# A change to a kernel

A Trainium2 kernel in raw Bass. Each change is traced through the code before it is run; then its result is given, and at the end why.

## The kernel

This version passes the check below. Parts that the changes do not touch are left out, as marked.

~~~python
import numpy as np
import concourse.bass as bass
from concourse import mybir
from concourse.bass import ds
from contextlib import ExitStack
F32 = mybir.dt.float32
F16 = mybir.dt.float16
I32 = mybir.dt.int32
U32 = mybir.dt.uint32
ALU = mybir.AluOpType
ACT = mybir.ActivationFunctionType
AX = mybir.AxisListType
def early_fusion_layer(nc: bass.Bass, x, txt, w_emb, b_emb, pos, cls, w_qkv, b_qkv, gate_w, gate_bias,
                       w1, w2, w3, w1s, w2s, w3s, out):
    NS, CH, IMG, _ = x.shape
    NW, D = txt.shape[1], txt.shape[2]
    PATCH = 16
    SIDE = IMG // PATCH
    NP = SIDE * SIDE
    T = NP + 1 + NW
    NE, _, FI = w1.shape
    TOPK = 2
    DM, DT = 128, D - 128
    KC = CH * PATCH * PATCH // 128
    IC = FI // 128
    EPS = 1e-5
    SCALE = float(D) ** -0.5
    LIMIT = 10.0
    SILU_LIMIT = float(LIMIT / (1.0 + np.exp(-LIMIT)))
    G = 4
# ... lines 31 to 45 stand in the diff
            return ctx.enter_context(nc.sbuf_tensor(name, shape, dt))
        def sem(name):
            return ctx.enter_context(nc.semaphore(name))
# ... lines 49 to 53 left out
        ident16 = sb("ident16", [128, 128], F16)
        before = sb("before", [128, 128], F16)
# ... lines 56 to 58 left out
        logits = sb("logits", [128, NS * NE])
        mhalf = sb("mhalf", [128, G])
# ... lines 61 to 67 stand in the diff
            words = cols if dt != F16 else (cols + 1) // 2
            ap = arena[:, at:at + words]
            assert at + words <= ARENA, (at, words, ARENA)
            return (ap if dt == F32 else ap.bitcast(dt)), at + words
# ... lines 72 to 115 left out
        EQ = 8
# ... lines 117 to 122 left out
        zrow = emb[:, e0 + 5 * D:e0 + 6 * D].bitcast(F16)
        e0 += 6 * D
# ... lines 125 to 154 stand in the diff
            a, o = carve(o, NR)
            rt.append(a)
        best, o = carve(o, 8 * NS)
        best = best.rearrange("p (k t) -> p k t", k=8)
        mask16, o = carve(o, NR, F16)
        small, o = carve(o, 6 * NE)
# ... lines 161 to 175 stand in the diff
        const_ready = sem("const_ready")
        wemb_in, x_in0, x_in1, pos_in, txt_in, wq_in, gate_in = map(
            sem, ("wemb_in", "x_in0", "x_in1", "pos_in", "txt_in", "wq_in", "gate_in"))
        cls_sum, cls_row, pos_sum = sem("cls_sum"), sem("cls_row"), sem("pos_sum")
        x_patch = sem("x_patch")
        patch_t, patch_a, patch_v = sem("patch_t"), sem("patch_a"), sem("patch_v")
        emb_done, tok_a, tok_v = sem("emb_done"), sem("tok_a"), sem("tok_v")
        tok_t, tok_h = sem("tok_t"), sem("tok_h")
# ... lines 184 to 191 left out
        vc_full, vc_free = sem("vc_full"), sem("vc_free")
        s_full, max_ready, exp_done = sem("s_full"), sem("max_ready"), sem("exp_done")
        hi_ready, lo_ready, rows_out = sem("hi_ready"), sem("lo_ready"), [sem("rows_out0"), sem("rows_out1")]
        zero_out, idz_out = sem("zero_out"), sem("idz_out")
        e_abs, e_exp, mask_ready, rank_done, slots_ready, btab_ready = map(
            sem, ("e_abs", "e_exp", "mask_ready", "rank_done", "slots_ready", "btab_ready"))
        btab_shared = sem("btab_shared")
        ids_out, ids_in = sem("ids_out"), sem("ids_in")
# ... lines 200 to 214 stand in the diff
        UCOLS = [2 * FI, 2 * FI, IC * D]
        SHARED_W = [w1s, w3s, w2s]
        ROUTED_W = [w1, w3, w2]
# ... lines 218 to 226 left out
        for g in range(NG + 2):
            if g + 1 < NG:
                TR += [("xm", g + 1), ("xt", g + 1)]
            if 0 <= g - 1 < NG:
                TR += [("p", g - 1)]
# ... lines 232 to 237 stand in the diff
                VC += [("v", g, 0), ("v", g, 1)]
# ... lines 239 to 244 stand in the diff
        def _(sp):
            def load_unit(u):
# ... lines 247 to 249 left out
                src = SHARED_W[m] if e == NE else ROUTED_W[m][e]
                done = stage_in[u % 2]
# ... lines 252 to 276 left out
            for k in range(2):
                b1 = b_qkv[k * D:(k + 1) * D].rearrange("(p a) -> p a", a=1)
                sp.dma_start(bq[:, 2 * k:2 * k + 1], b1[0:DM, :]).then_inc(wq_in, 16)
                sp.dma_start(bq[0:DT, 2 * k + 1:2 * k + 2], b1[DM:D, :]).then_inc(wq_in, 16)
            sp.dma_start(gw_m, gate_w[0:DM, :]).then_inc(gate_in, 16)
            sp.dma_start(gw_t[0:DT, :], gate_w[DM:D, :]).then_inc(gate_in, 16)
            sp.dma_start(gbias[0:T, :], gate_bias.partition_broadcast(T)).then_inc(gate_in, 16)
            sp.wait_ge(cls_sum, 1)
# ... lines 285 to 300 stand in the diff
                if g < NG:
# ... lines 302 to 304 left out
                if g >= 2:
# ... lines 306 to 372 stand in the diff
                eng.wait_ge(patch_t, NPT // 2)
            P = SIDE * HALF
# ... lines 375 to 377 left out
        def _(pool):
            IO = bass.IndirectOffsetOnAxis
            links = [0]
            def link(ins):
                links[0] += 1
                ins.then_inc(pool_link, 1)
                pool.wait_ge(pool_link, links[0])
# ... lines 385 to 388 left out
            for m in (identf, ident16):
                pool.affine_select(out=m[:, :], in_=m[:, :], compare_op=ALU.not_equal, fill=1.0, base=0,
                                   pattern=[[-1, 128]], channel_multiplier=1).then_inc(const_ready, 1)
            pool.memset(zrow[:, :], 0.0).then_inc(const_ready, 1)
            pool.affine_select(out=before[:, :], in_=ones16[:, :], compare_op=ALU.is_gt, fill=0.0, base=0,
                               pattern=[[1, 128]], channel_multiplier=-1).then_inc(const_ready, 1)
            pool.memset(mhalf[:, :], -0.5).then_inc(const_ready, 1)
            pool.iota(rankof[:, :], pattern=[[-1, NE]], base=NE, channel_multiplier=0,
# ... lines 397 to 403 stand in the diff
            def unit_max(u):
# ... lines 405 to 421 left out
            for g in range(NG + 2):
# ... lines 423 to 433 left out
                if g >= 2:
                    pool.wait_ge(hi_ready, g - 1)
                    pool.tensor_tensor(rows[0:T, :, D:2 * D], xs[0:T, g % 2, :, :], rows[0:T, :, 0:D],
                                       ALU.subtract).then_inc(lo_ready, 1)
            pool.wait_ge(slots_ready, 1)
# ... lines 439 to 494 stand in the diff
        @block.scalar
        def _(act):
            def unit_hi(u):
# ... lines 498 to 500 left out
                at = w_at(e, m)
                act.activation(W16[:, at:at + n], stage[:, u % 2, 0:n], ACT.Copy,
                               scale=wscale[:, 3 * e + m:3 * e + m + 1]).then_inc(w_hi, 1)
# ... lines 504 to 544 left out
            for g in range(NG + 2):
# ... lines 546 to 582 left out
                if g >= 2:
                    bank = use_ready(act, "sm", g - 2)
                    act.activation(xsT[:, 0, :], banks[:, bank, 0:G * T], ACT.Copy).then_inc(tr_free, 1)
                    bank = use_ready(act, "st", g - 2)
                    act.activation(xsT[0:DT, 1, :], banks[0:DT, bank, 0:G * T], ACT.Copy).then_inc(tr_free, 1)
                    bank = use_ready(act, "gate", g - 2)
                    act.activation(logits[0:T, (g - 2) * G * NE:(g - 1) * G * NE], banks[0:T, bank, 0:G * NE],
                                   ACT.Copy, scale=1.0 / XSC).then_inc(tr_free, 1)
            act.wait_ge(e_abs, 1)
            act.activation(rt[1][0:T, :], rt[0][0:T, :], ACT.Exp).then_inc(e_exp, 1)
# ... lines 593 to 642 stand in the diff
            pe.wait_ge(const_ready, 1)
            def patch_transposes(f):
                pe.wait_ge(x_patch, CH * (f + 1))
                for n in range(f * 2 * KC, (f + 1) * 2 * KC):
# ... lines 647 to 649 left out
                    for w in range(3):
                        mm = pe.transpose(banks[:, n % 2, w * SIDE * HALF:(w + 1) * SIDE * HALF],
# ... lines 652 to 714 left out
            for g in range(NG + 2):
# ... lines 716 to 756 left out
                if g >= 2:
# ... lines 758 to 762 left out
                    for s in range(G):
                        cols = slice(s * T, (s + 1) * T)
                        dst = banks[0:T, bank, s * NE:(s + 1) * NE]
                        pe.matmul(dst, xsT[:, 0, cols], gw_m, start=True, stop=False)
                        mm = pe.matmul(dst, xsT[0:DT, 1, cols], gw_t[0:DT, :], start=False, stop=True)
                    mm.then_inc(tr_full, 1)
            pe.wait_ge(mask_ready, 1)
            pe.matmul(banks[0:T, 4, 0:NR], before[0:T, 0:T], mask16[0:T, :], start=True, stop=True)
# ... lines 771 to 799 stand in the diff
                        lo = W16[:, ds(at + 2 * FI, 128)]
                        pe.matmul(dst, hi, xT[:, q, 0, :], start=True, stop=False)
                        pe.matmul(dst, hi, xT[:, q, 1, :], start=False, stop=False)
                        pe.matmul(dst, lo, xT[:, q, 0, :], start=False, stop=False)
# ... lines 804 to 836 stand in the diff
            pe.wait_ge(w_lo, NU)
# ... lines 838 to 859 stand in the diff
            def link(ins):
                links[0] += 1
                ins.then_inc(dve_link, 1)
                dve.wait_ge(dve_link, links[0])
# ... lines 864 to 1054 left out
            def over_t(a, n=T):
                return a[0:n, :].unsqueeze(1).to_broadcast([n, NS, NE])
# ... lines 1057 to 1062 stand in the diff
                link(dve.tensor_tensor(tmp, biased, over_e(best[:, 0, :]), ALU.is_equal))
                link(dve.tensor_tensor(tmp, tmp, over_t(rankof), ALU.mult))
# ... lines 1065 to 1068 left out
                if k == 0:
                    link(dve.scalar_tensor_tensor(biased, pick, -3e38, biased, ALU.mult, ALU.add))
            link(dve.tensor_tensor(best[R, 4, :], best[R, 2, :], best[R, 3, :], ALU.add))
# ... lines 1072 to 1078 stand in the diff
            link(dve.tensor_copy(a, banks[:, 5, 0:NR]))
            n = 1
            while n < NS:
                dve.tensor_copy(b[:, 0:n * NE], a[:, 0:n * NE])
                link(dve.tensor_tensor(b[:, n * NE:], a[:, n * NE:], a[:, 0:(NS - n) * NE], ALU.add))
                a, b = b, a
# ... lines 1085 to 1092 stand in the diff
            while n < NE:
                dve.tensor_copy(c1[:, 0:n], c0[:, 0:n])
                link(dve.tensor_tensor(c1[:, n:], c0[:, n:], c0[:, 0:NE - n], ALU.add))
# ... lines 1096 to 1113 stand in the diff
                                              ALU.is_ge, ALU.add))
            dve.tensor_copy(btab[:, PA:PA + PR], blk[:, 0, :])
            link(dve.memset(bscale[:, :, PA:PA + PR], 0.0))
            for e in range(NE):
                link(dve.tensor_scalar(blk[:, 1, :], blk[:, 0, :], float(e), None, ALU.is_equal))
                for k in range(5):
                    row = bscale[:, k, PA:PA + PR]
# ... lines 1121 to 1178 stand in the diff
        'L0_ffn_w1s', 'L0_ffn_w2s', 'L0_ffn_w3s']
def kernel(**inputs):
# ... lines 1181 to 1186 left out
    for name in _INS:
        a = _np.ascontiguousarray(inputs[name])
        arrays[f"in_{name}"] = a
        args.append(nc.dram_tensor(f"in_{name}", a.shape, _mybir.dt.from_np(a.dtype), kind="ExternalInput").ap())
# ... lines 1191 to 1193 left out
    args.append(nc.dram_tensor("out", (b, tokens, d), _mybir.dt.float32, kind="ExternalOutput").ap())
# ... lines 1195 to 1197 left out
~~~

## The check

Each version is built for the chip and then run in the instruction-level simulator with its race detector on. The run must end, and the outputs must be finite and agree with the reference within bounds. A version can fail by a data race, a semaphore race, a deadlock, NaN or inf, wrong values, a read of memory that it has not written, or a refusal by the build. The simulator fills memory that was never written with NaN and refuses most reads of bytes that still belong to an earlier tile. The race detector takes semaphore waits and drains, with what follows from them, as order. Queue order serves between TensorE's matmuls and transposes, except in the row-tile case below; on another engine it does not order a compute instruction's write after an earlier compute instruction's read, whatever the distance. It also counts as data races, when nothing orders them, two engines on one PSUM bank and 32-partition quadrant, reads included; two matmuls from different row tiles of one tiling mode into one bank and quadrant; and two Pool instructions in which different Q7 cores both read or both write the same 16 partitions, the cores being counted from each operand's start partition. A wait on an engine's compute instruction covers its earlier compute instructions. Most reads of SBUF or PSUM bytes last written under another tensor's name are refused, padding included.

## Change 1, to the kernel above

~~~diff
--- before.py
+++ after.py
@@ -31,15 +31,19 @@
     NG = NS // G
     XSC = 2.0 ** 11
     HSC = 2.0 ** 9
+    BW, SUB = 256, 2
     HALF = NS // 2
-    PA = -(-HALF * T // 128)
-    PR = (NS * T * TOPK + NE * 127) // 128
-    NPOS = PA + PR + PA
-    GAP = PA * 128 - HALF * T
-    xrows = nc.dram_tensor("xrows", [2 * PA * 128, 2 * D], F16).ap()
-    yshared = nc.dram_tensor("yshared", [2 * PA * 128, D], F32).ap()
-    yrouted = nc.dram_tensor("yrouted", [PR * 128, D], F32).ap()
-    slot_token = nc.dram_tensor("slot_token", [128 * PR, 1], I32).ap()
+    NTOK = NS * T
+    PS = -(-NTOK // BW)
+    PA = 8
+    PB = PS - PA
+    PR = (NTOK * TOPK + NE * (BW - 1)) // BW
+    NPOS = PS + PR
+    NSUB = PR * SUB
+    xrows = nc.dram_tensor("xrows", [PS * BW, 2 * D], F16).ap()
+    yshared = nc.dram_tensor("yshared", [PS * BW, D], F32).ap()
+    yrouted = nc.dram_tensor("yrouted", [PR * BW, D], F32).ap()
+    slot_table = nc.dram_tensor("slot_table", [128 * NSUB, 2], I32).ap()
     ctx = ExitStack()
     with ctx:
         def sb(name, shape, dt=F32):
@@ -61,7 +65,8 @@
         gbias = sb("gbias", [128, NE])
         btab = sb("btab", [128, NPOS + 2], I32)
         bscale = sb("bscale", [128, 5, NPOS + 2])
-        token_slot = sb("token_slot", [128, NS], I32)
+        yscale = sb("yscale", [128, NPOS, SUB])
+        pairs = sb("pairs", [128, NS, TOPK, 2])
         ARENA = 13200
         arena = sb("arena", [128, ARENA])
         def carve(at, cols, dt=F32):
@@ -125,30 +130,27 @@
         xpatch = emb[:, e0:e0 + CH * PATCH * IMG].rearrange("p (c w v) -> p c w v", c=CH, w=SIDE)
         assert e0 + CH * PATCH * IMG <= (NE * WE - EMB) // 2
         o = 0
-        xrow, o = carve(o, 2 * 2 * D, F16)
-        xT, o = carve(o, 2 * 4 * 128, F16)
-        HC = IC // 2
-        HW_ = HC * 128
+        xrow, o = carve(o, 2 * SUB * 2 * D, F16)
+        xT, o = carve(o, 2 * 4 * BW, F16)
+        ND = 3
+        HC = IC // ND
+        HW_ = HC * BW
         act_s, o = carve(o, 2 * HW_)
-        act_t, o = carve(o, 2 * HW_)
         act_h, o = carve(o, 2 * HW_)
-        hhi, o = carve(o, 4 * HW_, F16)
-        hlo, o = carve(o, 4 * HW_, F16)
-        ysb, o = carve(o, 2 * D)
-        yin, o = carve(o, 4 * 3 * D)
-        gidx, o = carve(o, 2)
-        tidx, o = carve(o, 8)
-        xrow = xrow.rearrange("p (r c) -> p r c", r=2)
+        hhi, o = carve(o, ND * HW_, F16)
+        hlo, o = carve(o, ND * HW_, F16)
+        ysb, o = carve(o, 2 * SUB * D)
+        yin, o = carve(o, 2 * G * D)
+        gidx, o = carve(o, 2 * SUB)
+        xrow = xrow.rearrange("p (r s c) -> p r s c", r=2, s=SUB)
         xT = xT.rearrange("p (r k c) -> p r k c", r=2, k=4)
         act_s = act_s.rearrange("p (r c) -> p r c", r=2)
-        act_t = act_t.rearrange("p (r c) -> p r c", r=2)
         act_h = act_h.rearrange("p (r c) -> p r c", r=2)
-        hhi = hhi.rearrange("p (q r c) -> p q r c", q=2, r=2)
-        hlo = hlo.rearrange("p (q r c) -> p q r c", q=2, r=2)
-        ysb = ysb.rearrange("p (r c) -> p r c", r=2)
-        yin = yin.rearrange("p (t k d) -> p t k d", t=4, k=3)
+        hhi = hhi.rearrange("p (r c) -> p r c", r=ND)
+        hlo = hlo.rearrange("p (r c) -> p r c", r=ND)
+        ysb = ysb.rearrange("p (r s d) -> p r s d", r=2, s=SUB)
+        yin = yin.rearrange("p (r g d) -> p r g d", r=2, g=G)
         gidx = gidx.bitcast(U32)
-        tidx = tidx.bitcast(U32)
         NR = NS * NE
         rt = []
         for _ in range(7):
@@ -161,15 +163,14 @@
         small = small.rearrange("p (k e) -> p k e", k=6)
         blk, o = carve(o, 2 * PR)
         blk = blk.rearrange("p (k b) -> p k b", k=2)
-        ids, o = carve(o, PR)
-        ids = ids.bitcast(I32)
+        ids, o = carve(o, 2 * NSUB)
+        ids = ids.rearrange("p (b k) -> p b k", k=2)
         slots, o = carve(o, 2 * NS)
         slots = slots.bitcast(I32).rearrange("p (k t) -> p k t", k=2)
         pidx, o = carve(o, 2 * NS)
         pidx = pidx.bitcast(I32).rearrange("p (k t) -> p k t", k=2)
         tmpi, o = carve(o, 2 * NS)
         tmpi = tmpi.bitcast(I32).rearrange("p (k t) -> p k t", k=2)
-        wts = sb("wts", [128, 2, NS])
         rankof = sb("rankof", [128, NE])
         iotab = sb("iotab", [128, PR])
         banks = ctx.enter_context(nc.psum_tensor("banks", [128, 8, 512], F32))
@@ -200,15 +201,14 @@
         xrow_in = [sem("xrow_in0"), sem("xrow_in1")]
         xrow_got = [sem("xrow_got0"), sem("xrow_got1")]
         xt_full, xt_ready = sem("xt_full"), sem("xt_ready")
-        gu_full, g_used, u_used = sem("gu_full"), sem("g_used"), sem("u_used")
+        gu_full = sem("gu_full")
         silu_ready, clamp_ready, hid_ready = sem("silu_ready"), sem("clamp_ready"), sem("hid_ready")
         hhi_ready, hlo_ready = sem("hhi_ready"), sem("hlo_ready")
         y_full, y_ready = sem("y_full"), sem("y_ready")
         y_out = [sem("y_out0"), sem("y_out1")]
-        gidx_ready, tidx_ready = sem("gidx_ready"), sem("tidx_ready")
-        yin_in = [sem(f"yin_in{k}") for k in range(4)]
-        yin_got = [sem(f"yin_got{k}") for k in range(4)]
-        ysum1, ysum2, tile_done = sem("ysum1"), sem("ysum2"), sem("tile_done")
+        gidx_ready, yscale_ready = sem("gidx_ready"), sem("yscale_ready")
+        yin_in = [sem("yin_in0"), sem("yin_in1")]
+        shared_added, first_added, second_added = sem("shared_added"), sem("first_added"), sem("second_added")
         out_done = sem("out_done")
         UNITS = [(e, m) for e in [NE] + list(range(NE)) for m in range(3)]
         NU = len(UNITS)
@@ -232,6 +232,8 @@
             if 0 <= g - 2 < NG:
                 TR += [("sm", g - 2), ("st", g - 2), ("gate", g - 2)]
         TRNO = {u: n for n, u in enumerate(TR)}
+        def n_of(c, r):
+            return ND * c + r
         VC = []
         for g in range(NG + 1):
             if g < NG:
@@ -239,6 +241,12 @@
             if g >= 1:
                 VC += [("c", g - 1, 0), ("c", g - 1, 1)]
         VCNO = {u: n for n, u in enumerate(VC)}
+        LOADS_AT = {}
+        for j in range(2, NG):
+            last = -(-(j + 1) * G * T // BW) - 1
+            LOADS_AT.setdefault(max(last, PA - 1) + PR if last >= PA else PA + PR - 2, []).append(j)
+        ADD_AT = {j: c + 2 for c, js in LOADS_AT.items() for j in js}
+        ZERO_DMAS = -(-(PS * BW - NTOK) // 128)
         NPT = 2 * KC * 2
         block = ctx.enter_context(nc.Block())
         @block.sync
@@ -285,16 +293,17 @@
             sp.dma_start(h[NP:NP + 1, :, :], row0[0:1, 2 * D:3 * D].unsqueeze(1).to_broadcast([1, NS, D])
                          ).then_inc(cls_row, 16)
             sp.wait_ge(const_ready, 3)
-            sp.dma_start(xrows[HALF * T:PA * 128, :], zrow[0:GAP, :]).then_inc(zero_out, 16)
-            sp.dma_start(xrows[PA * 128 + HALF * T:2 * PA * 128, :], zrow[0:GAP, :]).then_inc(zero_out, 16)
-            sp.dma_start(slot_token.rearrange("(p b) a -> p (b a)", p=128), zrow[:, 0:2 * PR].bitcast(I32)
+            for at in range(NTOK, PS * BW, 128):
+                n = min(128, PS * BW - at)
+                sp.dma_start(xrows[at:at + n, :], zrow[0:n, :]).then_inc(zero_out, 16)
+            sp.dma_start(slot_table.rearrange("(p b) a -> p (b a)", p=128), zrow[:, 0:4 * NSUB].bitcast(I32)
                          ).then_inc(idz_out, 16)
             for u in range(2, UNITS_EMB + 1):
                 load_unit(u)
             def store_rows(g):
                 sp.wait_ge(hi_ready, g + 1)
                 sp.wait_ge(lo_ready, g + 1)
-                at = g * G * T + (GAP if g >= NG // 2 else 0)
+                at = g * G * T
                 sp.dma_start(xrows[at:at + G * T, :].rearrange("(g t) d -> t g d", g=G), rows[0:T, :, :]
                              ).then_inc(rows_out[g % 2], 16)
             for g in range(NG + 2):
@@ -306,67 +315,62 @@
                     store_rows(g - 2)
             for k in range(2):
                 sp.wait_ge(rows_out[k], 16 * (NG // 2))
-            sp.wait_ge(zero_out, 32)
+            sp.wait_ge(zero_out, 16 * ZERO_DMAS)
             def load_rows(c, i=0):
                 if c >= 2:
                     sp.wait_ge(xt_full, c - 1 + 2 * i)
-                sp.dma_start(xrow[:, c % 2, :], xrows[ds((c + 2 * i) * 128, 128), :]).then_inc(xrow_in[c % 2], 16)
+                at = (c - (PR if c >= PA else 0) + 2 * i) * BW
+                sp.dma_start(xrow[:, c % 2, :, :], xrows[ds(at, BW), :].rearrange("(s p) d -> p s d", s=SUB)
+                             ).then_inc(xrow_in[c % 2], 16)
             def store_y(c, i=0):
-                sp.wait_ge(y_ready, c + 1 + 2 * i)
+                sp.wait_ge(y_ready, SUB * (c + 1 + 2 * i))
                 if PA <= c < PA + PR:
-                    rows_of_y = yrouted[ds((c - PA + 2 * i) * 128, 128), :]
+                    rows_of_y = yrouted[ds((c - PA + 2 * i) * BW, BW), :]
                 else:
-                    rows_of_y = yshared[ds((c - (PR if c >= PA else 0) + 2 * i) * 128, 128), :]
-                sp.dma_start(rows_of_y, ysb[:, c % 2, :]).then_inc(y_out[c % 2], 16)
+                    rows_of_y = yshared[ds((c - (PR if c >= PA else 0) + 2 * i) * BW, BW), :]
+                sp.dma_start(rows_of_y.rearrange("(s p) d -> p s d", s=SUB), ysb[:, c % 2, :, :]
+                             ).then_inc(y_out[c % 2], 16)
+            def load_y(j):
+                last = -(-(j + 1) * G * T // BW) - 1
+                last += PR if last >= PA else 0
+                sp.wait_ge(y_out[0], 16 * (last // 2 + 1))
+                sp.wait_ge(y_out[1], 16 * ((last + 1) // 2))
+                if j >= 2:
+                    sp.wait_ge(shared_added, j - 1)
+                sp.dma_start(yin[0:T, j % 2, :, :], yshared[j * G * T:(j + 1) * G * T, :]
+                             .rearrange("(g t) d -> t g d", g=G)).then_inc(yin_in[j % 2], 16)
+            def store_out(j):
+                sp.wait_ge(second_added, 16 * G * (j + 1))
+                src = h[:, G * j:G * j + G, :]
+                dst = out[G * j:G * j + G, :, :]
+                sp.dma_start(dst[:, 1:NP + 1, :].rearrange("b t d -> t b d"), src[0:NP, :, :]).then_inc(out_done, 16)
+                sp.dma_start(dst[:, 0:1, :].rearrange("b t d -> t b d"), src[NP:NP + 1, :, :]).then_inc(out_done, 16)
+                sp.dma_start(dst[:, NP + 1:T, :].rearrange("b t d -> t b d"), src[NP + 1:T, :, :]).then_inc(out_done, 16)
             for c in range(4):
                 load_rows(c)
-            with sp.Fori(0, (PA - 5) // 2) as i:
+            with sp.Fori(0, (PA - 4) // 2) as i:
                 for s in range(2):
                     load_rows(4 + s, i)
                     store_y(s, i)
-            load_rows(PA - 1)
-            store_y(PA - 5)
             for c in range(PA - 4, PA):
                 store_y(c)
-            with sp.Fori(0, (PR - 2) // 2) as i:
+            load_y(0)
+            load_y(1)
+            with sp.Fori(0, (PR - 4) // 2) as i:
                 for s in range(2):
                     store_y(PA + s, i)
-            def load_y(t, k, gap):
-                sp.wait_ge(tile_done, t - 3)
-                sp.dma_start(yin[0:T, k, 0, :], yshared[ds(t * T + gap, T), :]).then_inc(yin_in[k], 16)
-            def store_out(t):
-                sp.wait_ge(tile_done, t + 4)
-                src = h[:, ds(t, 4), :]
-                dst = out[ds(t, 4), :, :]
-                sp.dma_start(dst[:, 1:NP + 1, :].rearrange("b t d -> t b d"), src[0:NP, :, :]).then_inc(out_done, 16)
-                sp.dma_start(dst[:, 0:1, :].rearrange("b t d -> t b d"), src[NP:NP + 1, :, :]).then_inc(out_done, 16)
-                sp.dma_start(dst[:, NP + 1:T, :].rearrange("b t d -> t b d"), src[NP + 1:T, :, :]).then_inc(out_done, 16)
-            def y_stored(c, i=0):
-                sp.wait_ge(y_out[0], 16 * (c // 2 + 1 + i))
-                sp.wait_ge(y_out[1], 16 * ((c - 1) // 2 + 1 + i))
-            L0 = PA + PR - 2
-            store_y(L0)
-            store_y(L0 + 1)
-            y_stored(L0 + 1)
-            for k in range(4):
-                sp.dma_start(yin[0:T, k, 0, :], yshared[k * T:(k + 1) * T, :]).then_inc(yin_in[k], 16)
-            NJ = (PA - 1) // 2
-            with sp.Fori(1, NJ) as j:
-                for s in range(2):
-                    store_y(L0 + 2 + s, j - 1)
-                y_stored(L0 + 1, j)
-                for k in range(4):
-                    load_y(4 * j + k, k, (j // 4) * GAP)
-                store_out(4 * (j - 1))
-            for c in range(L0 + 2 * NJ, NPOS):
-                store_y(c)
-            sp.wait_ge(y_out[0], 16 * ((NPOS + 1) // 2))
-            sp.wait_ge(y_out[1], 16 * (NPOS // 2))
-            for t in range(4 * NJ, NS):
-                load_y(t, t % 4, GAP)
-            for t in range(4 * (NJ - 1), NS, 4):
-                store_out(t)
-            sp.wait_ge(out_done, 48 * NS // 4)
+            for c in range(PA + PR, PA + PR + 2):
+                load_rows(c)
+                store_y(c - 4)
+            for c in range(PA + PR + 2, NPOS + 4):
+                if c < NPOS:
+                    load_rows(c)
+                store_y(c - 4)
+                for j in LOADS_AT.get(c - 4, []):
+                    load_y(j)
+            for j in range(NG):
+                store_out(j)
+            sp.wait_ge(out_done, 48 * NG)
         def patches_apart(eng, copy, f, c):
             eng.wait_ge(x_in0 if f == 0 else x_in1, 16 * HALF)
             if f == 1:
@@ -397,7 +401,7 @@
                       allow_small_or_imprecise_dtypes=True).then_inc(const_ready, 1)
             pool.iota(iotab[:, :], pattern=[[1, PR]], base=0, channel_multiplier=0,
                       allow_small_or_imprecise_dtypes=True).then_inc(const_ready, 1)
-            pool.iota(token_slot[:, :], pattern=[[HALF * T + GAP, 2], [T, HALF]], base=0,
+            pool.iota(pairs.bitcast(I32)[:, :, :, 0], pattern=[[T, NS], [0, TOPK]], base=0,
                       channel_multiplier=1).then_inc(const_ready, 1)
             pool.iota(btab[:, :], pattern=[[0, NPOS + 2]], base=NE, channel_multiplier=0).then_inc(const_ready, 1)
             pool.wait_ge(const_ready, 9)
@@ -439,56 +443,40 @@
             pool.wait_ge(idz_out, 16)
             for t in range(NS):
                 for k in range(TOPK):
-                    pool.indirect_dma_start(out=slot_token, out_offset=IO(pidx.bitcast(U32)[0:T, k, t:t + 1], 0),
-                                            in_=token_slot[0:T, t:t + 1], in_offset=None).then_inc(ids_out, 16)
+                    pool.indirect_dma_start(out=slot_table, out_offset=IO(pidx.bitcast(U32)[0:T, k, t:t + 1], 0),
+                                            in_=pairs.bitcast(I32)[0:T, t, k, :], in_offset=None).then_inc(ids_out, 16)
             pool.wait_ge(ids_out, 16 * NS * TOPK)
-            pool.dma_start(ids, slot_token.rearrange("(p b) a -> p (b a)", p=128)).then_inc(ids_in, 16)
+            pool.dma_start(ids.bitcast(I32), slot_table.rearrange("(p b) a -> p b a", p=128)).then_inc(ids_in, 16)
             pool.wait_ge(ids_in, 16)
             for k in range(2):
                 pool.wait_ge(rows_out[k], 16 * (NG // 2))
-            pool.wait_ge(zero_out, 32)
+            pool.wait_ge(zero_out, 16 * ZERO_DMAS)
             def gather_rows(c, i=0):
                 q = c % 2
                 pool.wait_ge(xt_full, c - 1 + 2 * i)
-                pool.tensor_copy(gidx[:, q:q + 1], ids.bitcast(U32)[:, ds(c - PA + 2 * i, 1)]).then_inc(gidx_ready, 1)
+                pool.tensor_copy(gidx[:, SUB * q:SUB * (q + 1)],
+                                 ids.bitcast(U32)[:, ds(SUB * (c - PA) + 2 * SUB * i, SUB), 0]).then_inc(gidx_ready, 1)
                 pool.compute_val(c - PA + 1 + 2 * i)
                 pool.wait_ge(ids_in, 16)
                 pool.wait_ge(gidx_ready, c - PA + 1 + 2 * i)
-                pool.indirect_dma_start(out=xrow[:, q, :], out_offset=None, in_=xrows,
-                                        in_offset=IO(gidx[:, q:q + 1], 0)).then_inc(xrow_got[q], 16)
-            def load_rows(c, i=0):
-                pool.wait_ge(xt_full, c - 1 + 2 * i)
-                pool.dma_start(xrow[:, c % 2, :], xrows[ds((c - PR + 2 * i) * 128, 128), :]
-                               ).then_inc(xrow_got[c % 2], 16)
-            def gather_y(t, k):
-                pool.tensor_copy(tidx[0:T, 2 * k:2 * k + 2], slots.bitcast(U32)[0:T, :, ds(t, 1)]
-                                 .rearrange("p k a -> p (k a)")).then_inc(tidx_ready, 1)
-                pool.compute_val(t + 1)
-                pool.wait_ge(slots_ready, 1)
-                pool.wait_ge(tidx_ready, t + 1)
-                for n in range(TOPK):
-                    pool.indirect_dma_start(out=yin[0:T, k, 1 + n, :], out_offset=None, in_=yrouted,
-                                            in_offset=IO(tidx[0:T, 2 * k + n:2 * k + n + 1], 0)).then_inc(yin_got[k], 16)
+                for u in range(SUB):
+                    pool.indirect_dma_start(out=xrow[:, q, u, :], out_offset=None, in_=xrows,
+                                            in_offset=IO(gidx[:, SUB * q + u:SUB * q + u + 1], 0)
+                                            ).then_inc(xrow_got[q], 16)
             with pool.Fori(0, PR // 2) as i:
                 for s in range(2):
                     gather_rows(PA + s, i)
-            load_rows(PA + PR)
-            for s in range(2):
-                load_rows(PA + PR + 1 + s)
             pool.wait_ge(y_out[0], 16 * ((PA + PR + 1) // 2))
             pool.wait_ge(y_out[1], 16 * ((PA + PR) // 2))
-            for k in range(4):
-                gather_y(k, k)
-            NJ = (PA - 1) // 2
-            with pool.Fori(1, NJ) as j:
-                for s in range(2):
-                    load_rows(PA + PR + 1 + s, j)
-                for k in range(4):
-                    pool.wait_ge(tile_done, 4 * j + k - 3)
-                    gather_y(4 * j + k, k)
-            for t in range(4 * NJ, NS):
-                pool.wait_ge(tile_done, t - 3)
-                gather_y(t, t % 4)
+            for first, last in ((0, 2), (2, 4), (4, 5), (5, 6), (6, 7), (7, 8)):
+                pool.wait_ge(shared_added, last)
+                for n, done in enumerate((first_added, second_added)):
+                    if n == 1:
+                        pool.wait_ge(first_added, 16 * G * last)
+                    for t in range(G * first, G * last):
+                        pool.indirect_dma_start(out=h[0:T, t, :], out_offset=None, in_=yrouted,
+                                                in_offset=IO(slots.bitcast(U32)[0:T, n, t:t + 1], 0),
+                                                compute_op=ALU.add).then_inc(done, 16)
         def use_ready(eng, kind, g):
             eng.wait_ge(tr_full, TRNO[kind, g] + 1)
             return 5 + TRNO[kind, g] % 3
@@ -593,50 +581,50 @@
             act.preload_act_table(ACT.Silu)
             def xt_evac(c, i=0):
                 act.wait_ge(xt_full, c + 1 + 2 * i)
-                act.activation(xT[:, c % 2, :, :], banks[:, 6 + c % 2, 0:256].bitcast(F16)
+                act.activation(xT[:, c % 2, :, :], banks[:, 6 + c % 2, :].bitcast(F16)
                                .rearrange("p (k c) -> p k c", k=4), ACT.Copy).then_inc(xt_ready, 1)
             def y_evac(c, i=0):
                 act.wait_ge(y_full, c + 1 + 2 * i)
                 if c >= 2:
                     act.wait_ge(y_out[c % 2], 16 * (c // 2 + i))
-                act.activation(ysb[:, c % 2, :], banks[:, 4 + c % 2, 0:D], ACT.Copy,
-                               scale=bscale[:, 4, ds(c + 2 * i, 1)]).then_inc(y_ready, 1)
+                for u in range(SUB):
+                    act.activation(ysb[:, c % 2, u, :], banks[:, 4 + u, 0:D], ACT.Copy,
+                                   scale=yscale[:, ds(c + 2 * i, 1), u]).then_inc(y_ready, 1)
             def step(c, i=0):
-                for r in range(2):
-                    n = 2 * c + r + 4 * i if type(i) is not int else 2 * c + r
-                    if r and type(i) is not int:
+                loop = type(i) is not int
+                for r in range(ND):
+                    n = ND * c + r + 2 * ND * i
+                    if r and loop:
                         act.compute_val(n + 1)
                         act.wait_ge(e_exp, 1)
                     act.wait_ge(gu_full, n + 1)
-                    act.activation(act_s[:, r, :], banks[:, r, 0:HW_], ACT.Silu,
+                    act.activation(act_s[:, n_of(c, r) % 2, :], banks[:, n_of(c, r) % 2, 0:HW_], ACT.Silu,
                                    scale=bscale[:, 0, ds(c + 2 * i, 1)]).then_inc(silu_ready, 1)
-                    if r == 0:
-                        if c + 1 < NPOS:
-                            xt_evac(c + 1, i)
-                        if c >= 2:
-                            y_evac(c - 2, i)
+                    if r == 1 and c + 1 < NPOS:
+                        xt_evac(c + 1, i)
                     if r:
                         act.wait_ge(e_exp, 1)
                     act.wait_ge(hid_ready, n + 1)
-                    act.activation(hhi[:, c % 2, r, :], act_h[:, r, :], ACT.Copy,
+                    act.activation(hhi[:, r, :], act_h[:, n_of(c, r) % 2, :], ACT.Copy,
                                    scale=bscale[:, 3, ds(c + 2 * i, 1)]).then_inc(hhi_ready, 1)
+                    if r == 1 and c >= 1:
+                        y_evac(c - 1, i)
             act.wait_ge(btab_shared, 1)
             xt_evac(0)
             step(0)
             step(1)
-            with act.Fori(0, (PA - 3) // 2) as i:
+            with act.Fori(0, (PA - 2) // 2) as i:
                 for s in range(2):
                     step(2 + s, i)
-            step(PA - 1)
             act.wait_ge(btab_ready, 1)
+            act.wait_ge(yscale_ready, 1)
             with act.Fori(0, PR // 2) as i:
                 for s in range(2):
                     step(PA + s, i)
-            with act.Fori(0, (PA - 1) // 2) as i:
+            with act.Fori(0, (PB - 1) // 2) as i:
                 for s in range(2):
                     step(PA + PR + s, i)
             step(NPOS - 1)
-            y_evac(NPOS - 2)
             y_evac(NPOS - 1)
         @block.tensor
         def _(pe):
@@ -771,29 +759,32 @@
             pe.matmul(banks[:, 5, 0:NR], ones16[0:T, :], mask16[0:T, :], start=True, stop=True).then_inc(rank_done, 1)
             def row_transposes(c, i=0):
                 q = c % 2
-                if c < PA:
-                    pe.wait_ge(xrow_in[q], 16 * (c // 2 + 1 + i))
+                if PA <= c < PA + PR:
+                    pe.wait_ge(xrow_got[q], 16 * SUB * ((c - PA) // 2 + 1 + i))
                 else:
-                    pe.wait_ge(xrow_got[q], 16 * (c // 2 - (PA + 1 - q) // 2 + 1 + i))
+                    pe.wait_ge(xrow_in[q], 16 * ((c - (PR if c >= PA else 0)) // 2 + 1 + i))
                 if c >= 2:
                     pe.wait_ge(xt_ready, c - 1 + 2 * i)
-                dst = banks[:, 6 + q, 0:256].bitcast(F16)
-                for k in range(2):
-                    pe.transpose(dst[:, k * 128:(k + 1) * 128], xrow[:, q, k * D:k * D + DM], ident16[:, :])
-                    for part in range(2):
-                        mm = pe.transpose(dst[64 * part:64 * part + 64, (2 + k) * 128:(3 + k) * 128],
-                                          xrow[:, q, k * D + DM:(k + 1) * D], ident16[:, :])
+                dst = banks[:, 6 + q, :].bitcast(F16)
+                for u in range(SUB):
+                    for k in range(2):
+                        pe.transpose(dst[:, k * BW + u * 128:k * BW + (u + 1) * 128],
+                                     xrow[:, q, u, k * D:k * D + DM], ident16[:, :])
+                        for part in range(2):
+                            at = (2 + k) * BW + u * 128
+                            mm = pe.transpose(dst[64 * part:64 * part + 64, at:at + 128],
+                                              xrow[:, q, u, k * D + DM:(k + 1) * D], ident16[:, :])
                 mm.then_inc(xt_full, 1)
-            def up_half(c, i, r, base):
+            def up_third(c, i, r, base):
                 q = c % 2
-                n = 2 * c + r + 4 * i
-                pe.wait_ge(xt_ready, c + 1 + 2 * i)
-                if c >= 1:
-                    pe.wait_ge(silu_ready, n - 1)
-                    pe.wait_ge(clamp_ready, n - 1)
+                n = ND * c + r + 2 * ND * i
+                if r == 0:
+                    pe.wait_ge(xt_ready, c + 1 + 2 * i)
+                if n_of(c, r) >= 2:
+                    pe.wait_ge(hid_ready, n - 1)
                 for k in range(HC):
                     for m in range(2):
-                        dst = banks[:, 2 * m + r, k * 128:(k + 1) * 128]
+                        dst = banks[:, 2 * m + n_of(c, r) % 2, k * BW:(k + 1) * BW]
                         at = base + m * WU + (HC * r + k) * 128
                         hi = W16[:, ds(at, 128)]
                         tails = W16[:, ds(at + FI, 128)]
@@ -804,33 +795,34 @@
                         pe.matmul(dst, tails, xT[:, q, 2, :], start=False, stop=False)
                         mm = pe.matmul(dst, tails, xT[:, q, 3, :], start=False, stop=True)
                 mm.then_inc(gu_full, 1)
-            def down_half(c, i, r, base):
-                q = c % 2
-                n = 2 * c + r + 4 * i
-                pe.wait_ge(hlo_ready, n + 1)
-                if r == 0 and c >= 2:
-                    pe.wait_ge(y_ready, c - 1 + 2 * i)
+            def down_third(c, i, r, base):
+                pe.wait_ge(hlo_ready, ND * c + r + 1 + 2 * ND * i)
+                if r == 0 and c >= 1:
+                    pe.wait_ge(y_ready, SUB * (c + 2 * i))
                 for k in range(HC):
                     at = base + 2 * WU + (HC * r + k) * D
                     hi = W16[:, ds(at, D)]
                     lo = W16[:, ds(at + IC * D, D)]
-                    dst = banks[:, 4 + q, 0:D]
-                    cols = slice(k * 128, (k + 1) * 128)
-                    first, last = r == 0 and k == 0, r == 1 and k == HC - 1
-                    pe.matmul(dst, hhi[:, q, r, cols], hi, start=first, stop=False)
-                    pe.matmul(dst, hhi[:, q, r, cols], lo, start=False, stop=False)
-                    mm = pe.matmul(dst, hlo[:, q, r, cols], hi, start=False, stop=last)
-                if r == 1:
+                    first, last = r == 0 and k == 0, r == ND - 1 and k == HC - 1
+                    for u in range(SUB):
+                        dst = banks[:, 4 + u, 0:D]
+                        cols = slice(k * BW + u * 128, k * BW + (u + 1) * 128)
+                        pe.matmul(dst, hhi[:, r, cols], hi, start=first, stop=False)
+                        pe.matmul(dst, hlo[:, r, cols], hi, start=False, stop=False)
+                        mm = pe.matmul(dst, hhi[:, r, cols], lo, start=False, stop=last)
+                if r == ND - 1:
                     mm.then_inc(y_full, 1)
             def step(c, i, up, down):
-                up_half(c, i, 0, up)
+                up_third(c, i, 0, up)
+                if down is not None:
+                    down_third(c - 1, i, 1, down)
+                up_third(c, i, 1, up)
                 if c + 1 < NPOS:
                     row_transposes(c + 1, i)
                 if down is not None:
-                    down_half(c - 1, i, 0, down)
-                up_half(c, i, 1, up)
-                if down is not None:
-                    down_half(c - 1, i, 1, down)
+                    down_third(c - 1, i, 2, down)
+                up_third(c, i, 2, up)
+                down_third(c, i, 0, up)
             def expert_at(p):
                 return pe.value_load(btab[0:1, ds(p, 1)], min_val=0, max_val=NE) * WE
             shared = NE * WE
@@ -838,22 +830,22 @@
             row_transposes(0)
             step(0, 0, shared, None)
             step(1, 0, shared, shared)
-            with pe.Fori(0, (PA - 3) // 2) as i:
+            with pe.Fori(0, (PA - 2) // 2) as i:
                 for s in range(2):
                     step(2 + s, i, shared, shared)
-            step(PA - 1, 0, shared, shared)
             pe.wait_ge(btab_ready, 1)
             with pe.Fori(0, PR // 2) as i:
-                for s in range(2):
-                    step(PA + s, i, expert_at(PA + s + 2 * i), expert_at(PA + s - 1 + 2 * i))
+                before_, here, next_ = (expert_at(PA + k + 2 * i) for k in (-1, 0, 1))
+                step(PA, i, here, before_)
+                step(PA + 1, i, next_, here)
             step(PA + PR, 0, shared, expert_at(PA + PR - 1))
-            with pe.Fori(0, (PA - 3) // 2) as i:
+            with pe.Fori(0, (PB - 3) // 2) as i:
                 for s in range(2):
                     step(PA + PR + 1 + s, i, shared, shared)
             step(NPOS - 2, 0, shared, shared)
             step(NPOS - 1, 0, shared, shared)
-            down_half(NPOS - 1, 0, 0, shared)
-            down_half(NPOS - 1, 0, 1, shared)
+            down_third(NPOS - 1, 0, 1, shared)
+            down_third(NPOS - 1, 0, 2, shared)
         @block.vector
         def _(dve):
             links = [0]
@@ -1057,6 +1049,7 @@
             scores = by_tile(rt[0])
             biased, first, second, tmp = by_tile(rt[1]), by_tile(rt[2]), by_tile(rt[3]), by_tile(rt[4])
             dve.wait_ge(gate_in, 48)
+            dve.wait_ge(const_ready, 9)
             link(dve.tensor_tensor(biased, scores, over_t(gbias), ALU.add))
             for k, pick in enumerate((first, second)):
                 link(dve.tensor_reduce(best[R, 0, :], biased, axis=AX.X, op=ALU.max))
@@ -1072,7 +1065,7 @@
             link(dve.tensor_scalar(best[R, 4, :], best[R, 4, :], 1e-6, None, ALU.max))
             link(dve.reciprocal(best[R, 4, :], best[R, 4, :]))
             for k in range(2):
-                dve.tensor_tensor(wts[R, k, :], best[R, 2 + k, :], best[R, 4, :], ALU.mult)
+                dve.tensor_tensor(pairs[R, :, k, 1], best[R, 2 + k, :], best[R, 4, :], ALU.mult)
             dve.tensor_tensor(mask16[R, :], rt[2][R, :], rt[3][R, :], ALU.add).then_inc(mask_ready, 1)
             dve.wait_ge(rank_done, 1)
             a, b = rt[4], rt[5]
@@ -1085,8 +1078,9 @@
                 n *= 2
             total, nblk, end, start = small[:, 0, :], small[:, 1, :], small[:, 2, :], small[:, 3, :]
             link(dve.tensor_tensor(b, a, banks[:, 5, 0:NR], ALU.subtract))
-            link(dve.tensor_scalar(total.bitcast(I32), a[:, (NS - 1) * NE:], 127.0, None, ALU.add))
-            link(dve.tensor_scalar(total.bitcast(I32), total.bitcast(I32), 7, None, ALU.logical_shift_right))
+            link(dve.tensor_scalar(total.bitcast(I32), a[:, (NS - 1) * NE:], float(BW - 1), None, ALU.add))
+            link(dve.tensor_scalar(total.bitcast(I32), total.bitcast(I32), BW.bit_length() - 1, None,
+                                   ALU.logical_shift_right))
             link(dve.tensor_copy(nblk, total.bitcast(I32)))
             c0, c1 = nblk, end
             n = 1
@@ -1096,18 +1090,17 @@
                 c0, c1 = c1, (small[:, 4, :] if n == 1 else small[:, 5, :])
                 n *= 2
             link(dve.tensor_tensor(start, c0, nblk, ALU.subtract))
-            link(dve.tensor_scalar(total, start, 128.0, None, ALU.mult))
+            link(dve.tensor_scalar(total, start, float(BW), None, ALU.mult))
             link(dve.tensor_tensor(a[R, :], b[R, :], banks[R, 4, 0:NR], ALU.add))
             link(dve.tensor_tensor(by_tile(a), by_tile(a), over_t(total), ALU.add))
             for k, pick in enumerate((first, second)):
                 link(dve.tensor_tensor(by_tile(b), by_tile(a), pick, ALU.mult))
                 link(dve.tensor_reduce(best[R, 5 + k, :], by_tile(b), axis=AX.X, op=ALU.add))
             link(dve.tensor_copy(slots[R, :, :], best[R, 5:7, :]))
-            shift = PR.bit_length() - 1
-            assert PR == 1 << shift
-            link(dve.tensor_scalar(pidx[R, :, :], slots[R, :, :], 127, shift, ALU.bitwise_and, ALU.logical_shift_left))
+            link(dve.tensor_scalar(pidx[R, :, :], slots[R, :, :], 127, None, ALU.bitwise_and))
             link(dve.tensor_scalar(tmpi[R, :, :], slots[R, :, :], 7, None, ALU.logical_shift_right))
-            dve.tensor_tensor(pidx[R, :, :], pidx[R, :, :], tmpi[R, :, :], ALU.bitwise_or).then_inc(slots_ready, 1)
+            dve.scalar_tensor_tensor(pidx[R, :, :], pidx[R, :, :], float(NSUB), tmpi[R, :, :], ALU.mult, ALU.add
+                                     ).then_inc(slots_ready, 1)
             link(dve.tensor_scalar(blk[:, 0, :], iotab[:, :], start[:, 1:2], None, ALU.is_ge))
             for e in range(2, NE):
                 link(dve.scalar_tensor_tensor(blk[:, 0, :], iotab[:, :], start[:, e:e + 1], blk[:, 0, :],
@@ -1121,58 +1114,49 @@
                     ins = dve.scalar_tensor_tensor(row, blk[:, 1, :], d5[:, k, e:e + 1], row, ALU.mult, ALU.add)
                     if k == 4:
                         link(ins)
-            dve.memset(best[:, 7, 0:1], 0.0).then_inc(btab_shared, 1)
-            dve.memset(best[:, 7, 1:2], 0.0).then_inc(btab_ready, 1)
+            dve.tensor_copy(yscale[:, :, :], bscale[:, 4, 0:NPOS].unsqueeze(2).to_broadcast([128, NPOS, SUB])
+                            ).then_inc(btab_shared, 1)
+            dve.memset(best[:, 7, 0:1], 0.0).then_inc(btab_ready, 1)
             def step(c, i=0):
-                for r in range(2):
-                    n = 2 * c + r + 4 * i
+                for r in range(ND):
+                    n = ND * c + r + 2 * ND * i
+                    q = n_of(c, r) % 2
                     p = ds(c + 2 * i, 1)
                     dve.wait_ge(gu_full, n + 1)
-                    dve.tensor_scalar(act_t[:, r, :], banks[:, 2 + r, 0:HW_], bscale[:, 1, p], bscale[:, 2, p],
+                    dve.tensor_scalar(act_h[:, q, :], banks[:, 2 + q, 0:HW_], bscale[:, 1, p], bscale[:, 2, p],
                                       ALU.min, ALU.max).then_inc(clamp_ready, 1)
                     dve.wait_ge(silu_ready, n + 1)
                     dve.wait_ge(clamp_ready, n + 1)
-                    if c >= 1:
-                        dve.wait_ge(hhi_ready, n - 1)
-                    dve.scalar_tensor_tensor(act_h[:, r, :], act_s[:, r, :], SILU_LIMIT, act_t[:, r, :],
+                    dve.scalar_tensor_tensor(act_h[:, q, :], act_s[:, q, :], SILU_LIMIT, act_h[:, q, :],
                                              ALU.min, ALU.mult).then_inc(hid_ready, 1)
                     dve.wait_ge(hid_ready, n + 1)
                     dve.wait_ge(hhi_ready, n + 1)
-                    if c >= 2:
-                        dve.wait_ge(y_full, c - 1 + 2 * i)
-                    dve.scalar_tensor_tensor(hlo[:, c % 2, r, :], act_h[:, r, :], bscale[:, 3, p],
-                                             hhi[:, c % 2, r, :], ALU.mult, ALU.subtract).then_inc(hlo_ready, 1)
-            def combine(t, k):
-                dve.wait_ge(yin_in[k], 4 * (t - k) + 16)
-                dve.wait_ge(yin_got[k], 8 * (t - k) + 32)
-                dve.scalar_tensor_tensor(yin[R, k, 0, :], yin[R, k, 1, :], wts[R, 0, ds(t, 1)], yin[R, k, 0, :],
-                                         ALU.mult, ALU.add).then_inc(ysum1, 1)
-                dve.wait_ge(ysum1, t + 1)
-                dve.scalar_tensor_tensor(yin[R, k, 0, :], yin[R, k, 2, :], wts[R, 1, ds(t, 1)], yin[R, k, 0, :],
-                                         ALU.mult, ALU.add).then_inc(ysum2, 1)
-                dve.wait_ge(ysum2, t + 1)
-                row = h[R, ds(t, 1), :].rearrange("p a d -> p (a d)")
-                dve.tensor_tensor(row, row, yin[R, k, 0, :], ALU.add).then_inc(tile_done, 1)
+                    dve.scalar_tensor_tensor(hlo[:, r, :], act_h[:, q, :], bscale[:, 3, p],
+                                             hhi[:, r, :], ALU.mult, ALU.subtract).then_inc(hlo_ready, 1)
+            def add_shared(j):
+                dve.wait_ge(yin_in[j % 2], 16 * (j // 2 + 1))
+                dve.tensor_tensor(h[R, G * j:G * j + G, :], h[R, G * j:G * j + G, :], yin[R, j % 2, :, :], ALU.add
+                                  ).then_inc(shared_added, 1)
             step(0)
             step(1)
-            with dve.Fori(0, (PA - 3) // 2) as i:
+            with dve.Fori(0, (PA - 2) // 2) as i:
                 for s in range(2):
                     step(2 + s, i)
-            step(PA - 1)
+            dve.wait_ge(ids_in, 16)
+            dve.tensor_tensor(yscale[:, PA:PA + PR, :], bscale[:, 4, PA:PA + PR].unsqueeze(2)
+                              .to_broadcast([128, PR, SUB]), ids[:, :, 1].rearrange("p (b s) -> p b s", s=SUB), ALU.mult
+                              ).then_inc(yscale_ready, 1)
             with dve.Fori(0, PR // 2) as i:
                 for s in range(2):
                     step(PA + s, i)
-            step(PA + PR)
-            step(PA + PR + 1)
-            NJ = (PA - 1) // 2
-            with dve.Fori(1, NJ) as j:
-                for s in range(2):
-                    step(PA + PR + s, j)
-                    for k in range(2):
-                        combine(4 * (j - 1) + 2 * s + k, 2 * s + k)
-            step(NPOS - 1)
-            for t in range(4 * (NJ - 1), NS):
-                combine(t, t % 4)
+            added = 0
+            for c in range(PA + PR, NPOS):
+                step(c)
+                while added < NG and (added < 2 or ADD_AT[added] <= c):
+                    add_shared(added)
+                    added += 1
+            for j in range(added, NG):
+                add_shared(j)
     return nc
 _INS = ['x', 'txt', 'L0_tok_W_emb', 'L0_tok_b_emb', 'L0_tok_pos_embedding', 'L0_tok_cls_token', 'L0_attn_W_qkv',
         'L0_attn_b_qkv', 'L0_ffn_gate_w', 'L0_ffn_gate_bias', 'L0_ffn_w1', 'L0_ffn_w2', 'L0_ffn_w3',
~~~

### Trace

1. The diff, in order.
   - Constants: `BW, SUB = 256, 2`, `PA = 8`, `PB = PS - PA`, new `PR`, `NSUB`; DRAM `xrows`, `yshared`, `yrouted`, `slot_table`.
   - SBUF: `yscale` and `pairs` added, `token_slot` and `wts` removed.
   - Arena: `xrow`, `xT`, `act_h`, `hhi`, `hlo`, `ysb`, `yin`, `ids` resized or reshaped; `act_t` and `tidx` removed.
   - Semaphores: `g_used`, `u_used`, `tidx_ready`, `yin_got`, `ysum*`, `tile_done` removed; `yscale_ready`, `shared_added`, `first_added`, `second_added` added.
   - SP: zero fill, `load_rows`, `store_y`, `load_y`, `store_out` and their loops.
   - Pool: `pairs` iota, id scatter, gathers, accumulating DMAs into `h`.
   - ACT: evacuations and a three-part step. PE: `row_transposes`, `up_third`, `down_third`, loops. DVE: route weights, slot arithmetic, `yscale`, three-part step, `add_shared`.

2. Shapes. The old code needs a power-of-two `PR` and an odd `PA`, and on SP and Pool its tile loop, with the four tiles before it, covers 28 of 32 tiles with `NJ = 7`. That fits NS=32, D=192, T=114, NE=8, FI=768, though the input shapes are not printed. Then NTOK=3648, PS=15, PB=7, PR=9336//256=36, NPOS=51, NSUB=72. `PA = 8` is a literal and does not depend on this inference.

3. Arena sum in words: 768+1024+1024+1024+768+768+768+1536+4=7684. Seven `rt` bring 9476, `best` 9732, `mask16` 9860, `small` 9908, `blk` 9980, `ids` 10124, then 192 more gives 10316, below 13200. Whether the wider `xrow` overlaps an early-phase buffer depends on the left-out lines 72 to 115. No finding rests on it.

4. Zero fill: rows 3648 to 3840 take pieces of 128 and 64, and `ZERO_DMAS` = 2, so both waits are for 32. `zrow[:, 0:4 * NSUB]` is 288 of 384 F16 columns, or 144 int32 words, matching 72×2. This agrees.

5. Does slot addressing stay in range? A slot is below 36·256=9216; `(slot & 127)*72 + (slot >> 7)` is at most 127·72+71=9215. The fp32 arithmetic is exact at this size. The iota half of `pairs` is covered by `dve.wait_ge(const_ready, 9)` and by Pool's own wait, and the weight half precedes `slots_ready`.

6. PSUM. `HW_` = 2·256 = 512 fp32, one bank. Up uses banks 0 to 3, down uses 4 and 5, and transposes use 6 and 7 with 1024 F16 = 2 KiB. The second `k` group starts after the first has closed, so the bank-wide clearing of written bits that the Trainium skill's PSUM page describes costs nothing. The down groups for u=0 and u=1 lie in separate banks.

7. Is single-buffered `hhi[:, r, :]` overwritten while PE reads it? ACT waits `gu_full` n+1. On PE, `down_third(c-1, 0)` precedes up 0 of c, `down_third(c-1, 1)` precedes up 1, and `down_third(c-1, 2)` precedes up 2. The TensorE page states that matmuls complete in program order, so this closes. `hlo` closes by the same wait on DVE.

8. Does `act_h[q]` race on DVE itself? `hlo` of n-2 reads it and clamp n writes it. Between them DVE waits `clamp_ready` n for clamp n-1, which covers the earlier read. ACT's read of n-2 is covered by `hhi_ready` n-1. `act_s` is covered by ACT's `hid_ready` wait. PE's `hid_ready` n-1 covers both readers of the up banks, since DVE waited for `silu_ready`.

9. Is the output bank handoff sound? `down_third(c, 0)` waits `y_ready` 2c, which is both evacuations of c-1. `ysb` reuse waits for `y_out` of c-2. These close.

10. SP loads. `load_rows(0..3)`, then `sp.Fori(0, (PA - 4) // 2)` has two trips: loads 4,5 and 6,7 with stores 0,1 and 2,3. Thus `xrow_in[0]` receives loads 0, 2, 4, 6, total 64, and `xrow_in[1]` also 64. Position 8 is fetched by Pool's `gather_rows(PA)` and raises `xrow_got[0]` instead.

11. PE shared loop: `pe.Fori(0, (PA - 2) // 2)` has three trips with `step(2 + s, i, ...)`.
    - Trip 0: positions 2 and 3; `row_transposes(3, 0)` waits `xrow_in[1]` ≥ 16·(1+1)=32, and `row_transposes(4, 0)` waits `xrow_in[0]` ≥ 16·3=48. Loads 3 and 4 meet them.
    - Trip 1: positions 4 and 5; the second transposes position 6 and waits for 16·(2+1+1)=64, met by load 6.
    - Trip 2: positions 6 and 7. The second calls `row_transposes(4, i)` with i=2, which is position 8.

12. Which semaphore does that last call use? The test is `if PA <= c < PA + PR`, made on the Python value c=4, so the else branch is traced: `pe.wait_ge(xrow_in[q], 16 * ((c - (PR if c >= PA else 0)) // 2 + 1 + i))`. That is `xrow_in[0]` ≥ 16·(2+1+2)=80, against a total of 64. The removed `step(PA - 1, 0, shared, shared)` used to make the crossing with c+1=PA, which picks `xrow_got`.

13. Can another increment supply the missing 16? The next DMA on `xrow_in[0]` is `load_rows(PA + PR)`, position 44. SP reaches it only after `store_y(7)` and the loop of routed stores. `store_y(7)` waits `y_ready` 16. ACT makes evacuation 7 in its step 8, behind `gu_full` for position 8, and its `xt_evac(8)` in step 7 already waits `xt_full` 9. PE cannot raise either while it stands at 80. The cycle is PE, ACT, SP, PE, and timing does not alter it.

14. Remaining places, briefly. The routed PE loop makes the same crossing: `row_transposes(PA + 2, 17)` waits `xrow_got[0]` ≥ 32·(1+1+17)=608, while 18 gathers of two DMAs give 576. The old Pool `load_rows` raised `xrow_got` for the later shared blocks; the new loads raise `xrow_in`. The accumulating DMAs into `h` are in two rounds, the second behind `first_added`, so no row is added to twice at once.

15. Forecast: the arithmetic, banks and buffer reuse traced above hold, but the wait for 80 on `xrow_in[0]` in the last shared trip is unmeetable on every schedule. Position 7 should stop PE and then ACT, SP, DVE and Pool. The expected first failure is a deadlock.

Verdict before the run: it deadlocks (chance of passing: 3 in 100).

### Result

The version failed with a data race.

~~~text
RaceCondition: Single-core race (core 0)
WRITE(arena) without proper synchronization with prior op READ(arena) that updates y_out1 to 16, but this WRITE only waited on y_out1 >= 0. The prior op is SDMA packets on HWDGE queue of SP (qSPDynamicHW) engines 0,1,2,3,4,5,6,7,8,9,10,11,12,13,14,15 (#130 on engine 0).
Prior Instruction I-279 :  SP DMACopy out=[dt.float32@yshared_set:R[SP_tmp_277][[192, 128], [24576, 2], [1, 192]], R64[SP_bcreg1_lo:SP_bcreg1_hi]] in=[dt.float32@arena_set+5760:[[13200, 128], [192, 2], [1, 192]], R64[SP_bcreg1_lo:SP_bcreg1_hi]] queue=qSPDynamicHW mode=Copy oob_is_err=True cce_op=AluOpType.bypass single_packet=False ant_dge_precooked=True  update:S[y_out1]+=16
Current Instruction I-1479 : ACT Activation out=[dt.float32@arena_set+5760:[[13200, 128], [1, 192]]] in=[dt.float32@banks_set+2048:[[4096, 128], [1, 192]], 0, dt.float32@yscale_set:R[Activation_tmp_1477][[102, 128], [2, 1]], 0] func=ActivationFunctionType.Copy  update:S[y_ready]++1
~~~

## Trying a fix

ACT's evacuation I-1479 rewrites arena+5760, `ysb[:, 1, 0, :]`, while SP's store I-279 reads it; ACT had waited only for `y_out1` >= 0. The change calls `y_evac(c - 1, i)` from `step(2 + s, i)`, so Python c=1 stands for positions 1, 3, 5, but `if c >= 2` drops the wait. Position 3 needs `y_out[1]` >= 16, which c=1 yields as 16*(0+i). Testing `c >= 1` supplies it. The same slip, a Python c deciding for a moving position, makes PE wait for 80 and 608 (steps 12 and 14); peeling the crossings cures those. Also, `store_out(j)` waits 64*(j+1), although the `second_added` increments of a batch's 8 tiles are unordered. The change has SP wait for whole batches, and Pool close each batch.

~~~diff
--- before.py
+++ after.py
@@ -341,5 +341,5 @@
                              .rearrange("(g t) d -> t g d", g=G)).then_inc(yin_in[j % 2], 16)
             def store_out(j):
-                sp.wait_ge(second_added, 16 * G * (j + 1))
+                sp.wait_ge(second_added, 16 * G * (2 * (j // 2 + 1) if j < 4 else j + 1))
                 src = h[:, G * j:G * j + G, :]
                 dst = out[G * j:G * j + G, :, :]
@@ -474,4 +474,6 @@
                     if n == 1:
                         pool.wait_ge(first_added, 16 * G * last)
+                        if first:
+                            pool.wait_ge(second_added, 16 * G * first)
                     for t in range(G * first, G * last):
                         pool.indirect_dma_start(out=h[0:T, t, :], out_offset=None, in_=yrouted,
@@ -586,5 +588,5 @@
             def y_evac(c, i=0):
                 act.wait_ge(y_full, c + 1 + 2 * i)
-                if c >= 2:
+                if c >= 1:
                     act.wait_ge(y_out[c % 2], 16 * (c // 2 + i))
                 for u in range(SUB):
@@ -830,14 +832,17 @@
             row_transposes(0)
             step(0, 0, shared, None)
-            step(1, 0, shared, shared)
             with pe.Fori(0, (PA - 2) // 2) as i:
                 for s in range(2):
-                    step(2 + s, i, shared, shared)
+                    step(1 + s, i, shared, shared)
+            step(PA - 1, 0, shared, shared)
             pe.wait_ge(btab_ready, 1)
-            with pe.Fori(0, PR // 2) as i:
+            with pe.Fori(0, PR // 2 - 1) as i:
                 before_, here, next_ = (expert_at(PA + k + 2 * i) for k in (-1, 0, 1))
                 step(PA, i, here, before_)
                 step(PA + 1, i, next_, here)
-            step(PA + PR, 0, shared, expert_at(PA + PR - 1))
+            before_, here, next_ = (expert_at(PA + PR + k) for k in (-3, -2, -1))
+            step(PA + PR - 2, 0, here, before_)
+            step(PA + PR - 1, 0, next_, here)
+            step(PA + PR, 0, shared, next_)
             with pe.Fori(0, (PB - 3) // 2) as i:
                 for s in range(2):
~~~

Odd evacuations now wait for the previous odd store, and at i=0 the count 0 is harmless. PE reaches position 8 with `xrow_got[0]` >= 32 and position 44 with `xrow_in[0]` >= 80, both supplied. Each `second_added` batch is complete before the next can increment it. Remaining risks are register use of the peeled expert loads, arena overlaps with left-out early buffers, and a late fault that the first race hid. Chance of passing: 77 in 100.

The patched version passed the check.

The run confirms the patched version as a whole, which was not run on a chip; no hunk was tested alone. By the code the patch cures the missing `ysb` wait, PE's two unmeetable waits and the mixed `second_added` counts. The stores of groups 0 and 2 now wait for their whole batch. The overlaps with left-out early buffers were named only as a risk.

## Why change 1 failed

A wait under a Python guard is either emitted or left out for every trip of a hardware loop.

The passing kernel also skipped this wait. There, evacuation p followed `xt_evac(p + 3)`, whose load was queued on SP behind `store_y(p - 2)`. Within one ring, a later packet's write comes after an earlier packet's read, which likely protected it. After the change, evacuation p follows only `xt_evac(p + 2)`.

On a chip, nothing printed orders the overwrite after the store's read, so a slow store could write wrong rows (not run).

The trace in hindsight. Step 9 went wrong: "`ysb` reuse waits for `y_out` of c-2. These close." It read the guard as if `c` were the running position, and step 15 repeated the error in saying that the buffer reuse holds. Putting `c` = 1, `i` = 1 into `y_evac` would have shown position 3 with no wait. Steps 11 and 12 applied exactly that distinction to PE and not to ACT.

The deadlock of steps 11 to 13 holds by the code. It lies later than position 3, and step 15 ranked it first only because the race was missed. Step 14's count of 608 against 576 is also right. The patched version has neither: on PE it runs shared positions 1 to 6 in the loop and position 7 apart, and it peels the last two routed positions.

Step 14 stopped short on the accumulating DMAs. `second_added` served tiles of two groups in flight, so one group's wait could be met by the other group's increments. The patched version keeps the one semaphore, waits for whole batches and holds each batch's second additions until the earlier batches' are complete.

To carry over. When a helper's guard tests a Python index and a hardware loop supplies the offset separately, evaluate the guard for each traced call and a later trip. If an evacuation moves one step earlier, recheck which DMA completion had covered the unguarded buffer reuse.
